# A change to a kernel

A Trainium2 kernel in Tile for eight cores. Each change is traced through the code before it is run; then its result is given, and at the end why.

## The inputs

From the reference program:

~~~python
kernel_name = 'mk_recurrent_d1_jaxref_r4_8a3611'
~~~

The reference program's inputs, by name, type and shape, before any split over the cores:

~~~text
L0_attn_x: bfloat16 [1, 4096, 256]
L0_attn_time_decay: bfloat16 [256]
L0_attn_time_first: bfloat16 [256]
L0_attn_time_mix_k: bfloat16 [1, 1, 256]
L0_attn_time_mix_v: bfloat16 [1, 1, 256]
L0_attn_time_mix_r: bfloat16 [1, 1, 256]
L0_attn_Wk: bfloat16 [256, 256]
L0_attn_Wv: bfloat16 [256, 256]
L0_attn_Wr: bfloat16 [256, 256]
L0_attn_Wo: bfloat16 [256, 256]
L0_ffn_cn_w1: bfloat16 [256, 256]
L0_ffn_cn_b1: bfloat16 [256]
L0_ffn_cn_w2: bfloat16 [256, 128]
L0_ffn_cn_b2: bfloat16 [128]
L0_ffn_cn_w3: bfloat16 [128, 64]
L0_ffn_cn_b3: bfloat16 [64]
L0_ffn_cn_w4: bfloat16 [64, 1]
L0_ffn_cn_b4: bfloat16 [1]
L0_ffn_gc_w1: bfloat16 [256, 128]
L0_ffn_gc_b1: bfloat16 [128]
L0_ffn_gc_w2: bfloat16 [128, 64]
L0_ffn_gc_b2: bfloat16 [64]
L0_ffn_gc_w3: bfloat16 [64, 1]
L0_ffn_gc_b3: bfloat16 [1]
L0_ffn_adaptive_range: bfloat16 [1]
~~~

## The kernel

This version passes the check below.

~~~python
import numpy as np
import ml_dtypes
from concourse import mybir
import concourse.bass as bass
from concourse.masks import make_identity
from concourse.libnrt import PhysicalAddress, get_dma_mask_from_physical, logical_to_physical_core_id
A = mybir.AluOpType
F = mybir.ActivationFunctionType
AX = mybir.AxisListType.X
f32 = mybir.dt.float32
bf = mybir.dt.bfloat16
LNEXP_SET = "natural_log_exp_and_others"
GELU_SET = "gelu_and_others"
EXP_SET = "exp_and_others"
def input_shard_spec():
    return {"L0_attn_x": (None, ("core_a", "core_b", "hbm"), None)}
def _rank_table():
    t = np.zeros((8, 128, 32), np.float32)
    for r in range(8):
        e = np.zeros((8, 2), np.float32)
        if r:
            e[r - 1] = 1.0
        t[r, :, 0:16] = e.reshape(-1)
        for j in range(8):
            t[r, :, 16 + j] = 512.0 * (r - 1 - j) if j < r else 0.0
            t[r, :, 24 + j] = 0.0 if j < r else 1e38
    return t
def _ramp_rows():
    n = 511 - np.arange(512)
    r = np.zeros((4, 512), np.float32)
    r[0::2] = 256 * (n // 256)
    r[1::2] = n % 256
    return r
def kernel(tc, ins, outs):
    nc = tc.nc
    with nc.allow_low_precision(reason="bf16 intermediates of a bf16 kernel"), tc.manual_schedule():
        _body(tc, nc, ins, outs[0])
def _body(tc, nc, ins, out):
    V, S, T, G, Y = nc.vector, nc.scalar, nc.tensor, nc.gpsimd, nc.sync
    I = {k.replace("L0_attn_", "").replace("L0_ffn_", ""): v[(slice(None),) * len(v.shape)] for k, v in ins.items()}
    RG = [list(range(8))]
    with tc.sbuf_pool(name="s", bufs=1) as P, \
            tc.psum_pool(name="pk", bufs=2) as PK, \
            tc.psum_pool(name="pr", bufs=1) as PR, \
            tc.psum_pool(name="ph", bufs=1) as PH, \
            tc.psum_pool(name="pm", bufs=3) as PM:
        def sb(name, shape, dt=bf):
            return P.tile(shape, dt, name=name)
        def mm(name, shape, dt=f32):
            return PM.tile(shape, dt, name=name, tag="mm")
        dump = PR.tile([128, 128], f32, name="dump", tag="tiny")
        def tiny(name, shape):
            return PR.tile(shape, f32, name=name, tag="tiny")
        def warm(n):
            for _ in range(n):
                T.matmul(dump[:, 0:128], lhsT=ident[:], rhs=ident[:], start=True, stop=True)
        xt = sb("xt", [128, 4, 256])
        xv = I["x"][0].rearrange("(n p) c -> p n c", p=128)
        Y.dma_start(out=xt[:, 2:4], in_=xv[:, 2:4])
        Y.dma_start(out=xt[:, 0:2], in_=xv[:, 0:2])
        W = {}
        def loadw(n):
            W[n] = sb("w_" + n, [128, 2, 256])
            Y.dma_start(out=W[n][:], in_=I[n].rearrange("(c p) d -> p c d", p=128))
        stA = sb("stA", [10, 128])
        stB = sb("stB", [7, 128])
        V.memset(stB[:], 0.0)
        def loadrow(q, t_, row, n):
            a = I[n]
            a = a[0, 0] if len(a.shape) == 3 else a
            q.dma_start(out=t_[row:row + 2, :], in_=a.rearrange("(c p) -> c p", p=128))
        loadrow(Y, stA, 4, "time_mix_k")
        loadw("Wk")
        loadrow(Y, stA, 6, "time_mix_v")
        loadrow(Y, stA, 8, "time_mix_r")
        loadw("Wv")
        loadw("Wr")
        loadw("cn_w1")
        gw1 = sb("gw1", [128, 2, 128])
        Y.dma_start(out=gw1[:], in_=I["gc_w1"].rearrange("(c p) d -> p c d", p=128))
        w2 = sb("w2", [128, 2, 128])
        Y.dma_start(out=w2[:], in_=I["cn_w2"].rearrange("(c p) d -> p c d", p=128))
        w3 = sb("w3", [128, 2, 128])
        V.memset(w3[:], 0.0)
        for h in range(2):
            Y.dma_start(out=w3[:, h, h * 64:h * 64 + 64], in_=I["cn_w3"])
        gw2 = sb("gw2", [128, 64])
        Y.dma_start(out=gw2[:], in_=I["gc_w2"])
        b1r = sb("b1r", [128, 128])
        V.memset(b1r[:], 0.0)
        Y.dma_start(out=b1r[0:2, :], in_=I["cn_b1"].rearrange("(c p) -> c p", p=128))
        brow = sb("brow", [1, 4])
        for n, w, row in (("cn_b2", 128, 0), ("gc_b1", 128, 1), ("cn_b3", 64, 2), ("gc_b2", 64, 3)):
            Y.dma_start(out=stB[row:row + 1, 0:w], in_=I[n].unsqueeze(0))
        Y.dma_start(out=stB[2:3, 64:128], in_=I["cn_b3"].unsqueeze(0))
        for n, row, o in (("cn_w4", 4, 0), ("gc_w3", 5, 0), ("cn_w4", 6, 64)):
            Y.dma_start(out=stB[row:row + 1, o:o + 64], in_=I[n].rearrange("p o -> o p"))
        for i, n in enumerate(("cn_b4", "gc_b3", "adaptive_range")):
            Y.dma_start(out=brow[:, i:i + 1], in_=I[n].unsqueeze(0))
        loadw("Wo")
        S.preload_act_table_set(LNEXP_SET)
        tenth = sb("tenth", [128, 1], f32)
        V.memset(tenth[:], 0.1)
        eps = sb("eps", [128, 1], f32)
        V.memset(eps[:], 1e-5)
        ones = sb("ones", [128, 256])
        V.memset(ones[:], 1.0)
        sgn = sb("sgn", [128, 2], f32)
        V.memset(sgn[0:64, 0:1], -1.0)
        V.memset(sgn[64:128, 0:1], 1.0)
        V.memset(sgn[0:64, 1:2], 1.0)
        V.memset(sgn[64:128, 1:2], -1.0)
        ident = sb("ident", [128, 128])
        make_identity(nc, ident[:])
        warm(30)
        loadrow(G, stA, 0, "time_decay")
        loadrow(G, stA, 2, "time_first")
        pid = G.partition_id()
        tab = sb("tab", [128, 32], f32)
        tdram = nc.inline_tensor(_rank_table(), "rank_table")
        G.dma_start(out=tab[:], in_=tdram[bass.ds(pid, 1)].rearrange("o p k -> (o p) k"))
        rrow = sb("rrow", [128, 512])
        V.memset(rrow[:], 0.0)
        w4r = sb("w4r", [128, 2, 128])
        V.memset(w4r[:], 0.0)
        rdram = nc.inline_tensor(_ramp_rows().astype(ml_dtypes.bfloat16), "ramp_rows")
        G.dma_start(out=rrow[0:4, :], in_=rdram[:, :])
        st = sb("st", [128, 4, 6], f32)
        mv = sb("mv", [128, 4, 2], f32)
        lnv = sb("lnv", [128, 4], f32)
        rstd = sb("rstd", [128, 4], f32)
        xn = sb("xn", [128, 4, 256])
        xT = sb("xT", [128, 2, 514])
        zero = sb("zero", [128, 1], f32)
        V.memset(zero[:], 0.0)
        def stats(h):
            for i in (2 * h, 2 * h + 1):
                V.bn_stats(st[:, i], xt[:, i])
            for i in (2 * h, 2 * h + 1):
                V.bn_aggr(mv[:, i], st[:, i])
            hs = slice(2 * h, 2 * h + 2)
            S.activation(lnv[:, hs], mv[:, hs, 1], F.Ln, bias=eps[:])
            S.activation(rstd[:, hs], lnv[:, hs], F.Exp, scale=-0.5)
        def norm_tile(i):
            V.tensor_scalar(xn[:, i], xt[:, i], mv[:, i, 0:1], rstd[:, i:i + 1], A.subtract, A.mult)
            tp = mm(f"tp{i}", [128, 2, 128], bf)
            for c in range(2):
                T.transpose(tp[:, c], xn[:, i, c * 128:(c + 1) * 128], ident[:])
            return tp
        def evac(i, tp):
            V.tensor_copy(xT[:, :, 2 + i * 128:130 + i * 128], tp[:])
        WA, WB = {}, {}
        col = sb("col", [128, 10], f32)
        om = sb("om", [128, 6], f32)
        def wtrans(n, c, pool=None):
            tp = mm(f"t{n}{c}", [128, 256], bf) if pool is None else PH.tile([128, 256], bf, name=f"t{n}{c}", tag=pool)
            for d in range(2):
                T.transpose(tp[:, d * 128:(d + 1) * 128], W[n][:, d, c * 128:(c + 1) * 128], ident[:])
            return tp
        def wevac(q, n, c, tp):
            if c == 0:
                WA[n] = sb("A" + n, [128, 2, 256])
                WB[n] = sb("B" + n, [128, 2, 256])
            S.activation(WA[n][:, c], tp[:], F.Copy, scale=col[:, 4 + 2 * q + c:5 + 2 * q + c])
            S.activation(WB[n][:, c], tp[:], F.Copy, scale=om[:, 2 * q + c:2 * q + c + 1])
        mine1 = sb("mine1", [128, 2], f32)
        stats(1)
        V.bn_stats(st[:, 0], xt[:, 0])
        V.bn_stats(st[:, 1], xt[:, 1])
        colp = mm("colp", [128, 10])
        T.matmul(colp[:], lhsT=stA[:], rhs=ident[0:10, 0:10], start=True, stop=True)
        S.activation(col[:], colp[:], F.Copy)
        S.activation(om[:], colp[:, 4:10], F.Copy, scale=-1.0, bias=1.0)
        t3 = norm_tile(3)
        t2 = norm_tile(2)
        V.bn_aggr(mv[:, 0], st[:, 0])
        V.bn_aggr(mv[:, 1], st[:, 1])
        S.activation(lnv[:, 0:2], mv[:, 0:2, 1], F.Ln, bias=eps[:])
        S.activation(rstd[:, 0:2], lnv[:, 0:2], F.Exp, scale=-0.5)
        V.tensor_copy(mine1[:], t3[:, :, 127])
        ev1 = sb("ev1", [128, 8, 2], f32)
        with tc.collective(replica_groups=RG, shared_outs=[ev1[:]], sems=1) as cc:
            inc = cc.remote_dma_broadcast_einops(ev1[:], mine1[:], remote_sem=cc.sems[0], repeat="R p f -> S p R f")
            cc.wait_inc(cc.sems[0], inc, acquire=[ev1[:]])
        wk0 = wtrans("Wk", 0, "h10")
        wk1 = wtrans("Wk", 1, "h11")
        evac(3, t3)
        ew0 = sb("ew0", [128, 2], f32)
        S.activation(ew0[:], col[:, 0:2], F.Exp)
        wevac(0, "Wk", 0, wk0)
        t1 = norm_tile(1)
        evac(2, t2)
        t0 = norm_tile(0)
        evac(1, t1)
        wevac(0, "Wk", 1, wk1)
        evac(0, t0)
        wn0 = sb("wn0", [128, 2], f32)
        G.tensor_scalar(wn0[:], ew0[:], -1.0, None, A.mult)
        w4c = sb("w4c", [128, 2, 4])
        wb = wn0[:].unsqueeze(2).to_broadcast([128, 2, 2])
        G.tensor_copy(w4c[:, :, 0:2], wb)
        G.tensor_tensor(w4c[:, :, 2:4], wb, w4c[:, :, 0:2], A.subtract)
        w4p = mm("w4p", [4, 2, 128], bf)
        wn = sb("wn", [128, 2], f32)
        G.tensor_tensor(wn[:], w4c[:, :, 0], w4c[:, :, 2], A.add)
        smp = tiny("smp", [128, 2])
        for c in range(2):
            for i in range(4):
                T.matmul(smp[:, c:c + 1], lhsT=xn[:, i, c * 128:(c + 1) * 128], rhs=ones[:, 0:1], start=(i == 0), stop=(i == 3))
        wv0 = wtrans("Wv", 0, "h10")
        for c in range(2):
            T.transpose(w4p[:, c], w4c[:, c], ident[:])
        S.activation(w4r[0:4], w4p[:], F.Copy)
        wevac(1, "Wv", 0, wv0)
        wv1 = wtrans("Wv", 1, "h11")
        wevac(1, "Wv", 1, wv1)
        for c in range(2):
            wevac(2, "Wr", c, wtrans("Wr", c))
        ind = sb("ind", [128, 512])
        G.memset(ind[:], 0.0)
        G.memset(ind[0:2, :], 1.0)
        G.affine_select(out=ind[0:2, :], in_=ind[0:2, :], compare_op=A.is_ge, fill=0.0, base=0, pattern=[[1, 512]], channel_multiplier=-256)
        G.affine_select(out=ind[0:2, :], in_=ind[0:2, :], compare_op=A.is_ge, fill=0.0, base=255, pattern=[[-1, 512]], channel_multiplier=256)
        k = [PK.tile([128, 512], f32, name=f"k{c}", tag="k") for c in range(2)]
        def proj(dst, n, c, ramp=False):
            cs_ = slice(c * 128, (c + 1) * 128)
            for i in range(2):
                T.matmul(dst, lhsT=WA[n][:, i, cs_], rhs=xT[:, i, 2:514], start=(i == 0), stop=False, skip_group_check=True)
            for i in range(2):
                T.matmul(dst, lhsT=WB[n][:, i, cs_], rhs=xT[:, i, 1:513], start=False, stop=(i == 1 and not ramp), skip_group_check=True)
            if ramp:
                T.matmul(dst, lhsT=w4r[:, c], rhs=rrow[:], start=False, stop=True, skip_group_check=True)
        pr1 = sb("pr1", [128, 8, 2], f32)
        V.tensor_tensor(pr1[:], ev1[:], tab[:, 0:16].rearrange("p (j f) -> p j f", j=8), A.mult)
        V.tensor_reduce(xT[:, :, 1], pr1[:].rearrange("p j f -> p f j"), AX, A.add)
        proj(k[0][:], "Wk", 0, ramp=True)
        proj(k[1][:], "Wk", 1, ramp=True)
        w1 = W["cn_w1"]
        w1t = sb("w1t", [128, 2, 256])
        V.tensor_scalar(w1t[:, 0], w1[:, 1], sgn[:, 0:1], None, A.mult)
        V.tensor_scalar(w1t[:, 1], w1[:, 0], sgn[:, 1:2], None, A.mult)
        X1 = sb("X1", [128, 4, 256])
        X2 = sb("X2", [128, 4, 256])
        def xpair(dst, wm, h):
            xp = mm(f"xp{h}", [128, 2, 256])
            for j in range(2):
                i = 2 * h + j
                for c in range(2):
                    T.matmul(xp[:, j], lhsT=xT[:, c, 2 + i * 128:130 + i * 128], rhs=wm[:, c], start=(c == 0), stop=(c == 1))
            return xp
        M = sb("M", [128, 2, 513], f32)
        mine2 = sb("mine2", [128, 8], f32)
        mx1 = sb("mx1", [128, 1], f32)
        we = sb("we", [128, 2, 512])
        v = sb("v", [128, 2, 512])
        junk = sb("junk", [128, 512])
        V.memset(M[:, :, 0], -1e38)
        ew = sb("ew", [128, 2], f32)
        V.tensor_scalar(ew[:], wn[:], -1.0, None, A.mult)
        sgb = sb("sgb", [128, 2], f32)
        V.tensor_tensor(sgb[:], wn[:], col[:, 2:4], A.add)
        V.tensor_scalar(sgb[:], sgb[:], -0.5, None, A.mult)
        WD = sb("WD", [128, 2, 8], f32)
        for c in range(2):
            V.scalar_tensor_tensor(WD[:, c], tab[:, 16:24], ew[:, c:c + 1], tab[:, 24:32], A.mult, A.add)
        V.tensor_copy(mine2[:, 6:8], smp[:])
        def mscan(c):
            V.tensor_tensor_scan(M[:, c, 1:513], zero[:].to_broadcast([128, 512]), k[c][:], -1e38, A.add, A.max)
        mscan(0)
        V.tensor_scalar(mine2[:, 0:1], M[:, 0, 512:513], -1.0, None, A.mult)
        V.tensor_reduce(mx1[:], k[1][:], AX, A.max)
        V.tensor_scalar(mine2[:, 3:4], mx1[:], -1.0, None, A.mult)
        vps = []
        for c in range(2):
            vp = mm(f"v{c}", [128, 512])
            proj(vp[:], "Wv", c)
            vps.append(vp)
        S.activation(we[:, 0], k[0][:], F.Exp, bias=mine2[:, 0:1], accum_out=mine2[:, 2:3])
        V.tensor_copy(v[:, 0], vps[0][:])
        S.activation(we[:, 1], k[1][:], F.Exp, bias=mine2[:, 3:4], accum_out=mine2[:, 5:6])
        for c in range(2):
            V.tensor_tensor_reduce(junk[:], we[:, c], vps[c][:], 1.0, 0.0, A.mult, A.add, accum_out=mine2[:, 3 * c + 1:3 * c + 2])
        tw = sb("tw", [128, 4, 256])
        for dst_, src_, sg_ in ((0, 128, 1.0), (64, 192, -1.0), (128, 0, -1.0), (192, 64, 1.0)):
            G.tensor_scalar(tw[:, :, dst_:dst_ + 64], xn[:, :, src_:src_ + 64], sg_, None, A.mult)
        ev2 = sb("ev2", [128, 8, 8], f32)
        with tc.collective(replica_groups=RG, shared_outs=[ev2[:]], sems=1) as cc:
            inc = cc.remote_dma_broadcast_einops(ev2[:], mine2[:], remote_sem=cc.sems[0], repeat="R p f -> S p R f")
            cc.wait_inc(cc.sems[0], inc, acquire=[ev2[:]])
        S.preload_act_table_set(GELU_SET)
        h1 = [PH.tile([128, 2, 256], f32, name=f"h1{h}", tag=f"h1{h}") for h in range(2)]
        def h1_init(h):
            T.matmul(h1[h][:].rearrange("p a b -> p (a b)"), lhsT=b1r[:], rhs=ind[:], start=True, stop=False, skip_group_check=True)
            for o in range(2):
                for c in range(2):
                    T.matmul(h1[h][:, o], lhsT=w1[:, c, o * 128:(o + 1) * 128], rhs=xT[:, c, 2 + h * 256:258 + h * 256], start=False, stop=False, skip_group_check=True)
        h1_init(0)
        cbp = tiny("cbp", [128, 10])
        T.matmul(cbp[:, 0:7], lhsT=stB[:], rhs=ident[0:7, 0:7], start=True, stop=True)
        T.matmul(cbp[:, 7:10], lhsT=ones[0:1, 0:128], rhs=brow[0:1, 0:3], start=True, stop=True)
        def wo_t(c):
            tp = mm(f"tWo{c}", [128, 256], bf)
            for d in range(2):
                T.transpose(tp[:, d * 128:(d + 1) * 128], W["Wo"][:, d, c * 128:(c + 1) * 128], ident[:])
            return tp
        h1_init(1)
        cb = sb("cb", [128, 4], f32)
        V.tensor_copy(cb[:], cbp[:, 0:4])
        w4b = sb("w4b", [128, 3])
        V.tensor_copy(w4b[:], cbp[:, 4:7])
        sc = sb("sc", [128, 4], f32)
        V.tensor_scalar(sc[:, 0:2], cbp[:, 7:9], 0.5, None, A.mult)
        V.tensor_scalar(sc[:, 2:3], cbp[:, 9:10], 0.3, None, A.mult)
        V.tensor_scalar(sc[:, 3:4], cbp[:, 9:10], 0.7, None, A.mult)
        mscan(1)
        e = sb("e", [128, 2, 512], f32)
        ea = sb("ea", [128, 2, 512], f32)
        eb = sb("eb", [128, 2, 512], f32)
        A2 = sb("A2", [128, 2, 512], f32)
        B2 = sb("B2", [128, 2, 512])
        th = sb("th", [128, 2, 512], f32)
        sg = sb("sg", [128, 2, 512])
        sr = sb("sr", [128, 2, 512])
        thr = sb("thr", [128, 2, 512])
        WoT = sb("WoT", [128, 2, 256])
        PQ = sb("PQ", [128, 2, 2], f32)
        pq8 = sb("pq8", [128, 2, 2, 8], f32)
        pS = sb("pS", [128, 2, 513])
        qS = sb("qS", [128, 2, 513])
        gm = sb("gm", [128, 2])
        gms = sb("gms", [128, 2], f32)
        NL = sb("NL", [128, 2, 8], f32)
        nO = sb("nO", [128, 2], f32)
        wt = sb("wt", [128, 2, 8], f32)
        Cc = sb("Cc", [128, 2], f32)
        e4 = ev2[:, :, 0:6].rearrange("p j (c s) -> p c s j", c=2)
        bv = sb("bv", [128, 2, 512])
        HS = (slice(0, 256), slice(256, 512))
        def scan(dst, c, h, data, init):
            V.tensor_tensor_scan(dst[:, c, 1 + 256 * h:257 + 256 * h], A2[:, c, HS[h]], data[:, c, HS[h]], init, A.mult, A.add)
        cs = sb("cs", [128, 3, 4], f32)
        cd = sb("cd", [128, 4], f32)
        negc = sb("negc", [128, 4], f32)
        g1 = sb("g1", [128, 2, 2, 256])
        g2 = sb("g2", [128, 2, 256])
        g3 = sb("g3", [128, 256])
        t4 = sb("t4", [128, 3, 4], f32)
        dg1 = sb("dg1", [128, 4, 128])
        dg2 = sb("dg2", [128, 4, 128])
        uu = sb("uu", [128, 4, 4], f32)
        base = sb("base", [128, 1], f32)
        num = sb("num", [128, 2, 512])
        den = sb("den", [128, 2, 512])
        qm = sb("qm", [128, 2, 512])
        gh1 = sb("gh1", [128, 1])
        gh2 = sb("gh2", [64, 1])
        thg = sb("thg", [128, 1], f32)
        def cyc_a(cy, h):
            if cy:
                for j in range(2):
                    t_ = 2 * h + j
                    for o in range(2):
                        osl = slice(o * 128, (o + 1) * 128)
                        dst = h1[h][:, o, j * 128:(j + 1) * 128]
                        if cy == 1:
                            T.matmul(dst, lhsT=X2[:, t_, osl], rhs=dg1[:, t_], start=False, stop=False, skip_group_check=True)
                        else:
                            T.matmul(dst, lhsT=X2[:, t_, osl], rhs=dg2[:, t_], start=False, stop=False, skip_group_check=True)
                            T.matmul(dst, lhsT=X1[:, t_, osl], rhs=dg2[:, t_], start=False, stop=True, skip_group_check=True)
            S.activation(g1[:, h], h1[h][:], F.Gelu)
        def cyc_b(cy, h):
            hp = mm(f"h2{cy}{h}", [128, 256])
            for c in range(2):
                T.matmul(hp[:], lhsT=w2[:, c], rhs=g1[:, h, c], start=(c == 0), stop=(c == 1))
            S.activation(g2[:, h], hp[:], F.Gelu, bias=cb[:, 0:1])
        def cyc_c(cy):
            hp = mm(f"h3{cy}", [128, 256])
            for h in range(2):
                T.matmul(hp[:], lhsT=w3[:, h], rhs=g2[:, h], start=(h == 0), stop=(h == 1))
            S.activation(g3[:], hp[:], F.Gelu, bias=cb[:, 2:3])
        arI = sb("arI", [128, 128])
        baseI = sb("baseI", [128, 128])
        up = sb("up", [128, 2, 4], f32)
        uq = sb("uq", [128, 2, 4], f32)
        def cyc_d(cy):
            h4p = mm(f"h4{cy}", [128, 4])
            for j in range(2):
                T.matmul(h4p[:, j:4:2], lhsT=g3[:, j * 128:(j + 1) * 128], rhs=w4b[:, 0:3:2], start=True, stop=True)
            S.activation(t4[:, cy], h4p[:], F.Tanh, scale=0.5, bias=sc[:, 0:1])
        def cyc_e1(h):
            for t_ in (2 * h, 2 * h + 1):
                V.scalar_tensor_tensor(dg2[:, t_], arI[:], t4[:, 1, t_:t_ + 1], baseI[:], A.mult, A.add)
        def mixers():
            G.tensor_scalar(cs[:, 1], t4[:, 1], sc[:, 2:3], base[:, 0:1], A.mult, A.add)
            G.tensor_tensor(uu[:, 0], negc[:], cs[:, 1], A.subtract)
            G.tensor_tensor(cd[:], negc[:], cs[:, 1], A.mult)
            G.tensor_tensor(uu[:, 2], cs[:, 0], cs[:, 1], A.add)
            G.tensor_scalar(uu[:, 1], cd[:], 1.0, None, A.add)
            G.tensor_scalar(up[:], uu[:, 0:2], sc[:, 2:3], None, A.mult)
            G.tensor_scalar(uq[:], uu[:, 0:2], base[:, 0:1], None, A.mult)
            G.tensor_tensor(uq[:], uq[:], uu[:, 1:3], A.add)
        def cyc_e2a():
            V.tensor_tensor(ab2[:], up[:], t4[:, 2].unsqueeze(1).to_broadcast([128, 2, 4]), A.mult)
        def cyc_e2b():
            V.tensor_tensor(ab3[:], ab2[:], uq[:], A.add)
        def diag3(ev, od, q=None):
            for t_ in ev:
                V.tensor_scalar(dg3[:, 0, t_], ident[:], ab3[:, 0, t_:t_ + 1], None, A.mult)
            for t_ in od:
                if q is None:
                    S.activation(dg3[:, 1, t_], ident[:], F.Copy, scale=ab3[:, 1, t_:t_ + 1])
                else:
                    q.tensor_scalar(dg3[:, 1, t_], ident[:], ab3[:, 1, t_:t_ + 1], None, A.mult)
        def rmul(i):
            ts_ = slice(i * 128, i * 128 + 128)
            V.tensor_tensor(rw[:, :, ts_], nd[:, :, ts_], rp[:, ts_].unsqueeze(1).to_broadcast([128, 2, 128]), A.mult)
        ab2 = sb("ab2", [128, 2, 4], f32)
        ab3 = sb("ab3", [128, 2, 4], f32)
        dg3 = sb("dg3", [128, 2, 4, 128])
        def sigma_th(c, h):
            S.activation(th[:, c, HS[h]], e[:, c, HS[h]], F.Tanh, scale=0.5, bias=sgb[:, c:c + 1])
        def sigma_sg(h, c=slice(0, 2)):
            G.tensor_scalar(sg[:, c, HS[h]], th[:, c, HS[h]], 0.5, 0.5, A.mult, A.add)
        def ndiff(h):
            G.tensor_tensor(num[:, :, HS[h]], pS[:, :, HS[h]], v[:, :, HS[h]], A.subtract)
        def nmul(h, m, c=slice(0, 2), q=G):
            q.tensor_tensor(num[:, c, HS[h]], num[:, c, HS[h]], m[:, c, HS[h]], A.mult)
        def nadd(h):
            G.tensor_tensor(num[:, :, HS[h]], num[:, :, HS[h]], v[:, :, HS[h]], A.add)
        def dqm(h):
            V.tensor_scalar(qm[:, :, HS[h]], qS[:, :, HS[h]], 1.0, None, A.subtract)
        def dden(h, hs=None):
            hs = HS[h] if hs is None else hs
            V.tensor_tensor(den[:, :, hs], qm[:, :, hs], sg[:, :, hs], A.mult)
        den1 = sb("den1", [128, 2, 256])
        dd = sb("dd", [128, 256], f32)
        rp = sb("rp", [128, 256])
        nd = sb("nd", [128, 2, 256])
        rd = sb("rd", [128, 2, 512])
        rw = sb("rw", [128, 2, 512])
        pp = sb("pp", [128, 128], f32)
        ri = sb("ri", [128, 128], f32)
        def spread(i):
            V.tensor_tensor(rp[:, i * 128:(i + 1) * 128], ri[:], dd[:, (1 - i) * 128:(2 - i) * 128], A.mult)
        def rwkv(i):
            ts_ = slice(i * 128, i * 128 + 128)
            sp = mm(f"sp{i}", [128, 256])
            for c in range(2):
                T.matmul(sp[:], lhsT=rw[:, c, ts_], rhs=WoT[:, c], start=(c == 0), stop=(c == 1))
            return sp
        def combine():
            V.tensor_reduce(gms[:], ev2[:, :, 6:8].rearrange("p j f -> p f j"), AX, A.add)
            V.tensor_scalar(gm[:], gms[:], 1.0 / 4096, None, A.mult)
            V.tensor_tensor(NL[:], e4[:, :, 0], WD[:], A.add)
            V.tensor_reduce(nO[:], NL[:], AX, A.min)
            V.scalar_tensor_tensor(Cc[:], ew[:], -512.0, nO[:], A.mult, A.subtract)
            V.tensor_tensor(wt[:], NL[:], nO[:].unsqueeze(2).to_broadcast([128, 2, 8]), A.subtract)
        def gap(c):
            V.scalar_tensor_tensor(e[:, c], M[:, c, 0:512], Cc[:, c:c + 1], k[c][:], A.max, A.subtract)
            if c == 0:
                V.tensor_scalar(ea[:, c], e[:, c], 0.0, None, A.min)
            G.tensor_scalar(eb[:, c], e[:, c], 0.0, None, A.max)
        def decay(c):
            S.activation(B2[:, c], eb[:, c], F.Exp, scale=-1.0)
            S.activation(A2[:, c], ea[:, c], F.Exp)
        def dg1_(t_):
            V.tensor_scalar(dg1[:, t_], ident[:], cs[:, 0, t_:t_ + 1], None, A.mult)
        def thr_(c):
            S.activation(thr[:, c], rps[c][:], F.Tanh, scale=0.5)
        cyc_a(0, 0)
        S.activation(v[:, 1], vps[1][:], F.Copy)
        cyc_a(0, 1)
        combine()
        cyc_b(0, 0)
        S.activation(WoT[:, 1], wo_t(1)[:], F.Copy, scale=0.5)
        cyc_b(0, 1)
        gcp0 = tiny("gcp0", [128, 1])
        for c in range(2):
            T.matmul(gcp0[:], lhsT=gw1[:, c], rhs=gm[:, c:c + 1], start=(c == 0), stop=(c == 1))
        S.activation(gh1[:], gcp0[:], F.Gelu, bias=cb[:, 1:2])
        S.activation(WoT[:, 0], wo_t(0)[:], F.Copy, scale=0.5)
        G.tensor_scalar(arI[:], ident[:], sc[:, 2:3], None, A.mult)
        gap(0)
        cyc_c(0)
        gcp1 = tiny("gcp1", [64, 1])
        T.matmul(gcp1[:], lhsT=gw2[:], rhs=gh1[:], start=True, stop=True)
        S.activation(gh2[:], gcp1[:], F.Gelu, bias=cb[0:64, 3:4])
        cyc_d(0)
        gap(1)
        gcp2 = tiny("gcp2", [128, 1])
        T.matmul(gcp2[:], lhsT=w4b[0:64, 1:2].to_broadcast([64, 128]), rhs=gh2[:], start=True, stop=True)
        S.activation(thg[:], gcp2[:], F.Tanh, scale=0.5, bias=sc[:, 1:2])
        x20 = xpair(X2, w1t, 0)
        S.preload_act_table_set(LNEXP_SET)
        S.activation(wt[:], wt[:], F.Exp, scale=-1.0)
        V.tensor_scalar(base[:], thg[:], sc[:, 3:4], 0.1, A.mult, A.add)
        V.tensor_copy(X2[:, 0:2], x20[:])
        V.tensor_scalar(cs[:, 0], t4[:, 0], sc[:, 2:3], base[:, 0:1], A.mult, A.add)
        V.tensor_scalar(ea[:, 1], e[:, 1], 0.0, None, A.min)
        decay(0)
        decay(1)
        x21 = xpair(X2, w1t, 1)
        V.tensor_tensor(pq8[:], e4[:, :, 1:3], wt[:].unsqueeze(2).to_broadcast([128, 2, 2, 8]), A.mult)
        dg1_(0)
        V.tensor_reduce(PQ[:], pq8[:], AX, A.add)
        G.tensor_scalar(negc[:], cs[:, 0], -1.0, None, A.mult)
        G.tensor_copy(pS[:, :, 0], PQ[:, :, 0])
        rps = []
        for c in range(2):
            rt = PK.tile([128, 512], f32, name=f"r{c}", tag="k")
            proj(rt[:], "Wr", c)
            rps.append(rt)
        S.preload_act_table_set(GELU_SET)
        V.tensor_tensor(bv[:, 0], B2[:, 0], v[:, 0], A.mult)
        dg1_(1)
        G.tensor_tensor(bv[:, 1, HS[0]], B2[:, 1, HS[0]], v[:, 1, HS[0]], A.mult)
        G.tensor_copy(qS[:, :, 0], PQ[:, :, 1])
        G.tensor_tensor(bv[:, 1, HS[1]], B2[:, 1, HS[1]], v[:, 1, HS[1]], A.mult)
        G.tensor_scalar(baseI[:], ident[:], base[:, 0:1], None, A.mult)
        scan(pS, 0, 0, bv, PQ[:, 0, 0:1])
        V.tensor_copy(X2[:, 2:4], x21[:])
        dg1_(2)
        dg1_(3)
        scan(qS, 0, 0, B2, PQ[:, 0, 1:2])
        scan(pS, 1, 0, bv, PQ[:, 1, 0:1])
        ndiff(0)
        scan(qS, 1, 0, B2, PQ[:, 1, 1:2])
        scan(pS, 0, 1, bv, pS[:, 0, 256:257])
        scan(pS, 1, 1, bv, pS[:, 1, 256:257])
        dqm(0)
        dump2 = tiny("dump2", [128, 512])
        def keep(n):
            for _ in range(n):
                T.matmul(dump2[:], lhsT=ident[:], rhs=xT[:, 0, 2:514], start=True, stop=True)
        cyc_a(1, 0)
        x10 = xpair(X1, w1, 0)
        keep(3)
        cyc_a(1, 1)
        cyc_b(1, 0)
        cyc_b(1, 1)
        sigma_th(0, 0)
        sigma_sg(0, 0)
        nmul(0, sg, 0)
        cyc_c(1)
        x11 = xpair(X1, w1, 1)
        sigma_th(1, 0)
        sigma_sg(0, 1)
        nmul(0, sg, 1)
        nadd(0)
        cyc_d(1)
        keep(1)
        for j in range(2):
            S.activation(X1[:, j], x10[:, j], F.Copy, scale=negc[:, j:j + 1])
        for j in range(2):
            V.tensor_scalar(X1[:, 2 + j], x11[:, j], negc[:, 2 + j:3 + j], None, A.mult)
        cyc_e1(0)
        cyc_e1(1)
        thr_(0)
        mixers()
        dden(0)
        scan(qS, 0, 1, B2, qS[:, 0, 256:257])
        V.tensor_scalar(den1[:], den[:, :, 0:256], 1.0, None, A.add)
        scan(qS, 1, 1, B2, qS[:, 1, 256:257])
        V.tensor_tensor(dd[:], den1[:, 0], den1[:, 1], A.mult)
        cyc_a(2, 0)
        cyc_a(2, 1)
        cyc_b(2, 0)
        cyc_b(2, 1)
        thr_(1)
        V.tensor_scalar(sr[:, 0], thr[:, 0], 0.5, 0.5, A.mult, A.add)
        nmul(0, sr, 0)
        V.tensor_tensor(pp[:], dd[:, 0:128], dd[:, 128:256], A.mult)
        V.reciprocal(ri[:], pp[:])
        V.tensor_scalar(sr[:, 1], thr[:, 1], 0.5, 0.5, A.mult, A.add)
        nmul(0, sr, 1)
        ndiff(1)
        keep(1)
        cyc_c(2)
        keep(1)
        sigma_th(0, 1)
        cyc_d(2)
        keep(4)
        sigma_th(1, 1)
        sigma_sg(1)
        nmul(1, sg)
        nadd(1)
        cyc_e2a()
        spread(0)
        cyc_e2b()
        V.tensor_tensor(nd[:, 0], num[:, 0, 0:256], den1[:, 1], A.mult)
        diag3((0, 1), (0, 1, 2))
        diag3((2, 3), ())
        diag3((), (3,), V)
        V.tensor_tensor(nd[:, 1], num[:, 1, 0:256], den1[:, 0], A.mult)
        spread(1)
        rmul(0)
        dqm(1)
        tz = sb("tz", [128, 2, 512])
        gz = sb("gz", [128, 4, 256])
        ot = [sb(f"ot{i}", [128, 256]) for i in range(4)]
        sgt = sb("sgt", [128, 4, 256])
        def gates(h):
            zp = PK.tile([128, 2, 256], f32, name=f"z{h}", tag="k")
            for j in range(2):
                T.matmul(zp[:, j], lhsT=dg3[:, 0, 2 * h + j], rhs=xn[:, 2 * h + j], start=True, stop=False)
                T.matmul(zp[:, j], lhsT=dg3[:, 1, 2 * h + j], rhs=tw[:, 2 * h + j], start=False, stop=True)
            S.activation(tz[:, h], zp[:].rearrange("p a b -> p (a b)"), F.Tanh, scale=0.5)
            return zp
        def gate(i, zp):
            h, j = divmod(i, 2)
            V.scalar_tensor_tensor(gz[:, i], tz[:, h, j * 256:(j + 1) * 256], 1.0, zp[:, j], A.add, A.mult)
        def weigh(i, sp):
            V.tensor_tensor(sgt[:, i], sp[:], gz[:, i], A.mult)
        def resid(i):
            V.tensor_tensor(ot[i][:], sgt[:, i], xt[:, i], A.add)
        z0 = gates(0)
        z1 = gates(1)
        sp0 = rwkv(0)
        rmul(1)
        keep(2)
        sp1 = rwkv(1)
        keep(2)
        T2, T3 = slice(256, 384), slice(384, 512)
        def nsr(ts_):
            V.tensor_tensor(num[:, :, ts_], num[:, :, ts_], sr[:, :, ts_], A.mult)
        def rmul_late(ts_):
            V.tensor_tensor(rw[:, :, ts_], num[:, :, ts_], rd[:, :, ts_], A.mult)
        gate(0, z0)
        dden(1, T2)
        weigh(0, sp0)
        dden(1, T3)
        resid(0)
        gate(1, z0)
        nsr(T2)
        weigh(1, sp1)
        nsr(T3)
        resid(1)
        ld = sb("ld", [128, 2, 256], f32)
        S.preload_act_table_set(LNEXP_SET)
        for ts_ in (T2, T3):
            lo = slice(ts_.start - 256, ts_.stop - 256)
            S.activation(ld[:, :, lo], den[:, :, ts_], F.Ln, bias=1.0)
            S.activation(rd[:, :, ts_], ld[:, :, lo], F.Exp, scale=-1.0)
        rmul_late(T2)
        sp2 = rwkv(2)
        gate(2, z1)
        weigh(2, sp2)
        rmul_late(T3)
        sp3 = rwkv(3)
        resid(2)
        gate(3, z1)
        weigh(3, sp3)
        resid(3)
        rc = [sb(f"rc{i}", [128, 7, 256]) for i in range(4)]
        ov = out[0].rearrange("(r n p) c -> n p r c", r=8, p=128)
        with tc.collective(replica_groups=RG, shared_outs=[r_[:] for r_ in rc], sems=4) as cc:
            for arm in tc.SwitchCoreId([mybir.EngineType.Pool, mybir.EngineType.SP], n=512):
                r = arm.logical % 8
                first = arm.logical - r
                par = arm.node_id_4 & 1
                dst = logical_to_physical_core_id(first, par, trn_type="TRN2")
                if r == 0:
                    tot = sum(bin(get_dma_mask_from_physical(logical_to_physical_core_id(first + q, par, trn_type="TRN2"), dst)).count("1") for q in range(1, 8))
                    cc.wait_entry_barrier(synchronizes=[r_[:] for r_ in rc])
                    for i in range(4):
                        Y.dma_start(out=ov[i][:, 0], in_=ot[i][:])
                        cc.wait_inc(cc.sems[i], tot, acquire=[rc[i][:]])
                        Y.dma_start(out=ov[i][:, 1:8], in_=rc[i][:])
                else:
                    pa = PhysicalAddress.from_phys(dst, node_id=arm.node_id_4)
                    mask = get_dma_mask_from_physical(int(arm) % 128, dst)
                    for i in range(4):
                        cc.remote_dma(rc[i][:, r - 1], ot[i][:], remote_sem=cc.sems[i], pid=pa.pnc, routing_id=pa.rid, dma_engine_mask=mask)
~~~

## The check

Each version is built for the chip and then run in the instruction-level simulator with its race detector on. The run must end, and the outputs must be finite and agree with the reference within bounds. A version can fail by a data race, a semaphore race, a deadlock, NaN or inf, wrong values, a read of memory that it has not written, or a refusal by the build. The simulator fills memory that was never written with NaN and refuses most reads of bytes that still belong to an earlier tile. Tile gives a tile its slot at its first write; tiles of one tag take their slots in the order in which the code first writes them, while other ready work may be reordered; a deadlock over slots is found when the kernel is built.

## Change 1, to the kernel above

~~~diff
--- before.py
+++ after.py
@@ -570,9 +570,9 @@
         V.tensor_scalar(sr[:, 0], thr[:, 0], 0.5, 0.5, A.mult, A.add)
         nmul(0, sr, 0)
         V.tensor_tensor(pp[:], dd[:, 0:128], dd[:, 128:256], A.mult)
-        V.reciprocal(ri[:], pp[:])
         V.tensor_scalar(sr[:, 1], thr[:, 1], 0.5, 0.5, A.mult, A.add)
         nmul(0, sr, 1)
+        V.reciprocal(ri[:], pp[:])
         ndiff(1)
         keep(1)
         cyc_c(2)
@@ -582,8 +582,8 @@
         keep(4)
         sigma_th(1, 1)
         sigma_sg(1)
+        T2, T3 = slice(256, 384), slice(384, 512)
         nmul(1, sg)
-        nadd(1)
         cyc_e2a()
         spread(0)
         cyc_e2b()
@@ -616,25 +616,22 @@
         z0 = gates(0)
         z1 = gates(1)
         sp0 = rwkv(0)
+        def rmul_late(ts_):
+            V.tensor_tensor(rw[:, :, ts_], num[:, :, ts_], rd[:, :, ts_], A.mult)
+        gate(0, z0)
         rmul(1)
         keep(2)
         sp1 = rwkv(1)
         keep(2)
-        T2, T3 = slice(256, 384), slice(384, 512)
-        def nsr(ts_):
-            V.tensor_tensor(num[:, :, ts_], num[:, :, ts_], sr[:, :, ts_], A.mult)
-        def rmul_late(ts_):
-            V.tensor_tensor(rw[:, :, ts_], num[:, :, ts_], rd[:, :, ts_], A.mult)
-        gate(0, z0)
+        weigh(0, sp0)
         dden(1, T2)
-        weigh(0, sp0)
-        dden(1, T3)
         resid(0)
         gate(1, z0)
-        nsr(T2)
+        dden(1, T3)
         weigh(1, sp1)
-        nsr(T3)
+        V.tensor_tensor(num[:, :, HS[1]], num[:, :, HS[1]], v[:, :, HS[1]], A.add)
         resid(1)
+        nmul(1, sr, q=V)
         ld = sb("ld", [128, 2, 256], f32)
         S.preload_act_table_set(LNEXP_SET)
         for ts_ in (T2, T3):
@@ -643,12 +640,11 @@
             S.activation(rd[:, :, ts_], ld[:, :, lo], F.Exp, scale=-1.0)
         rmul_late(T2)
         sp2 = rwkv(2)
-        gate(2, z1)
+        gate(3, z1)
+        rmul_late(T3)
         weigh(2, sp2)
-        rmul_late(T3)
         sp3 = rwkv(3)
         resid(2)
-        gate(3, z1)
         weigh(3, sp3)
         resid(3)
         rc = [sb(f"rc{i}", [128, 7, 256]) for i in range(4)]
~~~

### Trace

1. The diff, hunk by hunk.
- Hunk 1 moves `V.reciprocal(ri[:], pp[:])` below the write of `sr[:, 1]` and `nmul(0, sr, 1)`.
- Hunk 2 defines `T2, T3` earlier and drops `nadd(1)`, a GpSimd add into `num[:, :, HS[1]]`.
- Hunk 3 moves `rmul_late` and `gate(0, z0)` up, reorders `weigh(0, sp0)` and both `dden(1, ...)` calls, drops `nsr`, adds a VectorE add of `v` into `num[:, :, HS[1]]`, and adds `nmul(1, sr, q=V)`.
- Hunk 4 replaces `gate(2, z1)` by `gate(3, z1)`, moves `rmul_late(T3)` before `weigh(2, sp2)`, and drops the later `gate(3, z1)`.
- No pool, tag, shape or semaphore is altered.

2. Hunk 1: does anything read `ri` before its new place? Its only reader is `spread`, first called as `spread(0)` after `cyc_e2a()`. `pp` is written just above the moved line, and neither line now in between touches `pp` or `ri`. The order of write and read is kept.

3. Hunk 2: does a use of `num[:, :, 256:512]` fall between the old and new add? The chain begins with `ndiff(1)` (p − v), then `nmul(1, sg)` on GpSimd. From `spread(0)` through `rmul(1)` the code reads `num[:, 0, 0:256]` and `num[:, 1, 0:256]` through `nd`, the first half only. The second half stays untouched until the new VectorE add. GpSimd to VectorE is a cross-engine dependency on the tile `num`, and Tile generates that semaphore. The arithmetic is still ((p − v)·sg + v)·sr.

4. Is the new add legal? `num`, `v` and the output are bf16 in SBUF, shaped [128, 2, 256], and all start at partition 0, so the Vector-engine page's condition for a hang between inputs in different quadrants is not met. `nmul(1, sr, q=V)` expands to `V.tensor_tensor(num[:, 0:2, 256:512], ..., sr[:, 0:2, 256:512], A.mult)`. Both halves of `sr` are written in full by the two `V.tensor_scalar(sr[:, c], ...)` lines. It covers the columns of the two removed `nsr` calls, 256:384 and 384:512.

5. Does `rmul_late(T2)` see the finished `num`? It reads `num[:, :, 256:384]` and `rd[:, :, 256:384]`. The multiply stands before the `ld` loop in program order, and the ScalarE Exp writes `rd` in that loop. Both writers precede the read and Tile orders them.

6. `dden(1, T2)` and `dden(1, T3)` need `qm` and `sg` for the second half: `dqm(1)` follows `rmul(0)`, and `sigma_sg(1)` stands earlier. The Ln reads `den` after both. This holds.

7. Can the new VectorE order in hunk 3 form a cycle? `gate(0, z0)` waits for the Tanh in `gates(0)`, which waits for TensorE matmuls on `dg3[:, 0, 0]`, `dg3[:, 0, 1]` and their odd partners. Those diagonals were issued by `diag3` before `rmul(0)`. `sp0` needs `rw` from `rmul(0)`, also before. Nothing ahead of `gate(0, z0)` on TensorE needs `rmul(1)`: `z0`, `z1` and `sp0` come before `sp1`. `rmul(1)` comes next on VectorE, then `sp1` can run. For `mm` slots, `sp2` is first written after `weigh(0, sp0)` is issued, and with three slots `sp0`, `sp1`, `sp2` fit once `h42` has been read by its Tanh. No cycle appears.

8. Hunk 4: which writes fill `gz`? `gate(i, zp)` writes `gz[:, i]`, and `weigh(i, sp)` reads it. After the change the calls run `gate(0, z0)`, `gate(1, z0)`, `gate(3, z1)`. For i = 3, `divmod(3, 2)` gives h = 1, j = 1, so it reads `tz[:, 1, 256:512]` and `zp[:, 1]` and writes `gz[:, 3]`. For i = 2 (h = 1, j = 0) the removed line `gate(2, z1)` was the only caller. Hunks 1 to 3 add no such call, nor do the unchanged lines between them.

9. Following that to its reader: `weigh(2, sp2)` issues `V.tensor_tensor(sgt[:, 2], sp[:], gz[:, 2], A.mult)`. `gz` is `sb("gz", [128, 4, 256])`, its own tile in a pool with `bufs=1`, so no other tile's write stands in for it. Bytes 1024 to 1535 of each partition's row of `gz` are never written. The simulator holds NaN there, so the product is NaN and would pass through `resid(2)` into `ot[2]`. The read itself comes first, on every schedule and every core.

10. Rest of hunk 4: `rmul_late(T3)` before `weigh(2, sp2)` is harmless, as `rd[:, :, T3]` is written in the loop above and `sp3` follows it. `gate(3, z1)` stands before `weigh(3, sp3)`.

11. Weighing: the rearranged `num` chain closes, and one certain fault remains, `gz[:, 2]` read with no writer. The forecast is a failure at `weigh(2, sp2)` as a read of never-written memory; the NaN it would spread is its consequence.

Verdict before the run: it reads memory that it has not written, or goes out of bounds (chance of passing: 2 in 100).

### Result

The version read memory that it had not written, or went out of bounds.

~~~text
concourse.bass_interp.WorkerFailure: Worker process crashed during simulation: 1 (exit code 1), 2 (exit code 1), 3 (exit code 1), 4 (exit code 1), 5 (exit code 1), 6 (exit code 1), 7 (exit code 1), 8 (exit code 1)
Worker 1 raised RuntimeError: Attempt to read data for sbuf tensor gz_715 (id: 122) accessed memory that's uninitialized
(The other workers' errors are in this exception's `raised`, and on stderr.)
~~~

## Trying a fix

Steps 8 and 9 of the trace found this fault. The message's uninitialized sbuf tensor gz_715 (id: 122) is the tile gz: weigh(2, sp2) reads gz[:, 2], whose only writer, gate(2, z1), the change removed. Worker 1 is quoted; all eight crashed. The gate(2, z1) call has to return before weigh(2, sp2).

~~~diff
--- before.py
+++ after.py
@@ -641,4 +641,5 @@
         rmul_late(T2)
         sp2 = rwkv(2)
+        gate(2, z1)
         gate(3, z1)
         rmul_late(T3)
~~~

With gate(2, z1) back, gz[:, 0] to gz[:, 3] each have one writer ahead of their weigh call. It reads tz[:, 1, 0:256] and zp[:, 0] of z1, both written by gates(1), and needs no new tile or slot. The z1 tile stays live, and no later tile takes tag k. The moved num chain keeps ((p - v)*sg + v)*sr, with one bf16 rounding per step as before, so the values should agree. A second, hidden fault is the small remaining risk. Chance of passing: 95 in 100.

The patched version passed the check.

The run confirms that all four `gz` slices are written before they are read and that the outputs agree; the patched version was not run on a chip. The patch cures the fault and keeps the change's other moves, though no hunk was tested alone. Two gates, not one, now stand ahead of `rmul_late(T3)` on VectorE. By the code, `gate(2, z1)` could also stand after `rmul_late(T3)`, as long as it precedes `weigh(2, sp2)`; that order was not run.

## Why change 1 failed

The rule comes from the check's description: a version can fail by a read of memory that it has not written. `gate(i, zp)` fills one slice and `weigh(i, sp)` reads one, so each index weighed needs its own gate call first. Before the change the four calls `gate(0, z0)` to `gate(3, z1)` met this.

A chip would be harmed too (not run): by the code, `ot[2]` would be built from whatever bytes lay in that slice, so one of each core's four output tiles would lack its gate.

The trace in hindsight. The forecast was right. Step 8 decided it by listing the `gate` calls left after the change, and step 9 followed the missing slice to its reader. Both hold.

The failing run got as far as simulation, so the build went through, in line with step 7's finding of no slot cycle. The patched version's pass also supports the reordered `num` chain of steps 3 to 6 in the simulator.

To carry over. When a change reorders hand-unrolled calls that each fill one slice of a tile, list the indices still written and match them against the indices still read.
